# A change to a kernel

A Trainium2 kernel in raw Bass. Each change is traced through the code before it is run; then its result is given, and at the end why.

## The inputs

From the reference program:

~~~python
kernel_name = 'mk_gnn_preln_d4_gnn_r8_39b5a3'
~~~

The reference program's inputs, by name, type and shape:

~~~text
x: float32 [6250, 128]
src: int32 [106250]
dst: int32 [106250]
edge_attr_128: float32 [106250, 128]
edge_attr_128_n2: float32 [106250, 128]
edge_weight: float32 [106250]
L0_gnn_Wl1: float32 [128, 128]
L0_gnn_bl1: float32 [128]
L0_gnn_Wr1: float32 [128, 128]
L0_gnn_br1: float32 [128]
L0_gnn_att1: float32 [8, 16]
L0_gnn_bias1: float32 [128]
L0_gnn_Wl2: float32 [128, 64]
L0_gnn_bl2: float32 [64]
L0_gnn_Wr2: float32 [128, 64]
L0_gnn_br2: float32 [64]
L0_gnn_att2: float32 [1, 64]
L0_gnn_bias2: float32 [64]
L0_gnn_Wlin: float32 [64, 128]
L0_gnn_blin: float32 [128]
L1_gnn_W: float32 [128, 128]
L1_gnn_b: float32 [128]
L1_gnn_ln_gamma: float32 [128]
L1_gnn_ln_beta: float32 [128]
L2_gnn_W1: float32 [128, 128]
L2_gnn_b1: float32 [128]
L2_gnn_W2: float32 [128, 128]
L2_gnn_b2: float32 [128]
L2_gnn_g1: float32 [128]
L2_gnn_be1: float32 [128]
L2_gnn_W3: float32 [128, 128]
L2_gnn_b3: float32 [128]
L2_gnn_g2: float32 [128]
L2_gnn_be2: float32 [128]
L3_gnn_W_init: float32 [128, 128]
L3_gnn_W1: float32 [128, 128]
L3_gnn_b1: float32 [128]
L3_gnn_W2: float32 [128, 128]
L3_gnn_b2: float32 [128]
L3_gnn_W3: float32 [128, 128]
L3_gnn_b3: float32 [128]
~~~

## The kernel

This version passes the check below. Parts that the changes do not touch are left out, as marked.

~~~python
from contextlib import ExitStack
import numpy as np
import concourse.bass as bass
from concourse import mybir
ALU = mybir.AluOpType
ACT = mybir.ActivationFunctionType
F32 = mybir.dt.float32
I32 = mybir.dt.int32
BF16 = mybir.dt.bfloat16
AX_X = mybir.AxisListType.X
DVE = mybir.EngineType.DVE
PE = mybir.EngineType.PE
SP = mybir.EngineType.SP
POOL = mybir.EngineType.Pool
ACTE = mybir.EngineType.Activation
P = 128
N, D, E = 6250, 128, 106250
# ... lines 18 to 23 left out
GT = 4
RING = 4
DEEP = 12
# ... lines 27 to 31 left out
TILES = -(-((E + NB * (P - 1)) // P) // (GT * RING)) * GT * RING
GROUPS = TILES // GT
TCOL = -(-TILES // P)
TTAB = TCOL * P
# ... lines 36 to 38 left out
SLOPE = 0.2
NCH = 7
WMAX = D + 2 * H1 + 2
# ... lines 42 to 72 left out
        assert [s.num for s in self.pool] == list(self.ids)
# ... lines 74 to 91 left out
def wait(eng, sem, value):
    if not (isinstance(value, int) and value <= 0):
        eng.wait_ge(sem, value)
def pipeline(nc, pieces):
    most = max(late for _, late in pieces)
    def step(turn, u):
        for piece, late in pieces:
            slot = (u - late) % RING
            own = turn + (u - late - slot) // RING
            q = own * RING + slot
            if isinstance(q, int) and not 0 <= q < GROUPS:
                continue
            piece(q, slot, own)
    for t in range(GROUPS + most):
        step(t // RING, t % RING)
def gnn(nc, A, out):
    S = Sems(nc)
    ve, ac, pe, po, sp = nc.vector, nc.scalar, nc.tensor, nc.gpsimd, nc.sync
    with ExitStack() as ctx:
# ... lines 111 to 114 left out
        ident = sb("ident", [P, P])
        iota_row = sb("iota_row", [P, P])
        iota_col = sb("iota_col", [P, 1])
        ones = sb("ones", [P, P])
        real = sb("real", [P, P])
        before = sb("before", [P, P])
        beyond = sb("beyond", [P, GT, P])
        X = sb("X", [P, NB, D])
        ROOMS = sb("BUF", [P, 3 * NB, D])
        BUF = [ROOMS[:, i * NB:(i + 1) * NB, :] for i in range(3)]
        ACC = sb("ACC", [P, NB * WMAX])
        TABS = sb("TABS", [P, 8 * TTAB])
        LOCAL, WEIGHT, NEWSEG, KEY, TOTAL, LATER = (TABS[:, i * TTAB:(i + 1) * TTAB] for i in (0, 1, 3, 4, 5, 6))
# ... lines 128 to 136 left out
        attT = sb("attT", [P, H1])
# ... lines 138 to 143 left out
        G = sb("G", [P, RING, GT, D + H1])
        OH = sb("OH", [P, 2, GT, P])
# ... lines 146 to 148 left out
        bias = sb("bias", [P, D])
        gain = sb("gain", [P, D])
        att = sb("att", [P, D])
# ... lines 152 to 175 left out
        def psum(stack, name, shape):
            named[0] += 1
            return stack.enter_context(nc.psum_tensor(f"{name}_{named[0]}", shape, F32))
# ... lines 179 to 197 left out
        def wide(a, n=NB):
            return a.unsqueeze(1).broadcast_to([P, n, a.shape[1]])
# ... lines 200 to 377 left out
        def turned_round(number, starts):
# ... lines 379 to 397 left out
            for eng, kind, name, mine in ((sp, SP, "sync", range(0, CYCLE, 2)), (ac, ACTE, "scalar", range(1, CYCLE, 2))):
                at = first_block(eng, kind)
                settle(eng, name)
                for b in mine:
                    eng.dma_start(X[:, b, :], A["x"][bass.ds(at * P + b * P, P), :]).then_inc(S("x_loaded"), 16)
# ... lines 403 to 407 left out
        def tile_tables():
# ... lines 409 to 424 left out
            scaled = st[0][:, 40:40 + TCOL]
# ... lines 426 to 671 left out
        def dense(src, weight, dst, K=D, M=D, bias_of=None, scale=None, prepare=None, store=None,
# ... lines 673 to 681 left out
            with ExitStack() as ps:
# ... lines 683 to 719 left out
                def move(c, half):
# ... lines 721 to 730 left out
                    if store is not None:
                        sp.wait_ge(moved, c + 1)
                        settle(sp, "sync")
                        sp.dma_start(store.rearrange("(b p) d -> p b d", p=P)[:, at, :], to).then_inc(S("stored"), 16)
# ... lines 735 to 756 left out
                if store is not None:
                    sp.wait_ge(S("stored"), 16 * count)
            S.end_stage()
            begin()
        def two_dense(name, H, C, K, XL, XR, tab, rstd=None, blend=None):
            W = H * C
# ... lines 763 to 767 left out
            gap, inside = span[:, 0:H], span[:, H1:H1 + H]
# ... lines 769 to 773 left out
            with ExitStack() as ps:
# ... lines 775 to 779 left out
                def loads():
# ... lines 781 to 784 left out
                    sp.dma_start(att[:, 0:W], spread(A[f"L0_gnn_att{name}"].rearrange("h c -> (h c)"), W)
                                 ).then_inc(S("att"), 16)
                    sp.dma_start(attc[0:W, :], A[f"L0_gnn_att{name}"].rearrange("h (c a) -> (h c) a", a=1)
                                 ).then_inc(S("att"), 16)
                def store(c):
                    sp.wait_ge(S("moved"), 2 * c + 2)
                    settle(sp, "sync")
                    sp.dma_start(tab.rearrange("(b p) d -> p b d", p=P)[:, chunk(c)[1], :], XL[:, chunk(c)[1], :]
                                 ).then_inc(S("stored"), 16)
# ... lines 794 to 799 left out
                def mix(c):
# ... lines 801 to 811 left out
                    ve.tensor_tensor(m, m, wide(bias[:, 0:K], chunk(c)[0]), ALU.add).then_inc(S("mixed"), 1)
                def bend(c):
# ... lines 814 to 817 left out
                    ac.activation(POS[c % 2][:, 0:cols], MIX[c % 2][:, 0:cols], ACT.Relu).then_inc(S("bent"), 1)
# ... lines 819 to 830 left out
                def copy(c):
# ... lines 832 to 834 left out
                    ac.activation(XT[0:K, c % 2, 0:cols], tp[c % 2][0:K, 0:cols], ACT.Copy,
                                  bias=-1.0 if blend else 0.0).then_inc(S("copied"), 1)
# ... lines 837 to 859 left out
                def attention():
# ... lines 861 to 865 left out
                    ve.wait_ge(S("att"), 32)
# ... lines 867 to 902 left out
                sp.wait_ge(S("stored"), 16 * CHUNKS)
            S.end_stage()
        def meanwhile(row, width, steps):
            if row is not None:
                sp.dma_start(bias[:, 0:width], spread(row, width)).then_inc(S("row"), 16)
# ... lines 908 to 911 left out
        def blocks_of(engine, q):
            return nc.values_load_multi_w_load_instructions(
                BLOCK[0:1, bass.ds(q * GT, GT)], engines=(engine,), min_val=0, max_val=NB - 1,
                skip_runtime_bounds_check_because="a tile's block is a count of blocks, less one")[1]
# ... lines 916 to 926 left out
        def gathered(eng, q):
            eng.wait_ge(S(f"gathered{q % DEEP}"), 16 * GT * (q // DEEP + 1))
        def one_hot(tile, k, j, weighted=False):
# ... lines 930 to 992 left out
        def mixed_pass(xw, scale, result, ring_at, beside):
            meanwhile(*beside)
            RA = [at[:, r * CB * CB:(r + 1) * CB * CB, :].rearrange("p b d -> p (b d)") for at in ring_at for r in range(3)]
            R = G[:, :, :, :].rearrange("p r t d -> p (r t d)")[:, 0:RING * GT * D].rearrange(
# ... lines 997 to 1116 left out
        def three_passes(less_mean, rstd):
# ... lines 1118 to 1125 left out
            R = room[:, 0:deep_ring * GT * P].rearrange("p (r t d) -> p r t d", r=deep_ring, t=GT)
# ... lines 1127 to 1158 left out
            with ExitStack() as ps:
# ... lines 1160 to 1283 left out
                def hots(m):
# ... lines 1285 to 1287 left out
                    for j in range(GT):
                        last = one_hot(HOTS[m % 2], m % NEAR * GT, j, weighted=True)
                    last.then_inc(S("hot"), 1)
                def add_near(p, q):
                    m = p * NEAR + q
                    ve.wait_ge(S("near_summed"), m + 1)
                    blocks = blocks_of(DVE, q)
                    for j in range(GT):
                        at = rows[p][:, bass.ds(blocks[j], 1), :].rearrange("p a d -> p (a d)")
# ... lines 1297 to 1305 left out
                def finish(p, k):
# ... lines 1307 to 1312 left out
                    ve.tensor_tensor(t, rows[p][:, at, :].rearrange("p b d -> p (b d)"), DROW[m % 2][:, 0:blocks * P],
                                     ALU.mult).then_inc(S("scaled"), 1)
                    ve.wait_ge(S("scaled"), m + 1)
# ... lines 1316 to 1344 left out
                def copy_turned(c):
# ... lines 1346 to 1348 left out
                    ac.activation(XT[:, c % 2, 0:cols], turned[c % 2][:, 0:cols], ACT.Relu).then_inc(S("copied"), 1)
                def copy_hidden(c):
                    cols = chunk(c)[0] * P
                    ac.wait_ge(S("hidden"), c + 1)
                    ac.activation(HT[:, chunk(c)[2]], hidden[c % 2][:, 0:cols], ACT.Copy).then_inc(S("hidden_copied"), 1)
# ... lines 1354 to 1360 left out
                def store_rows(p, k):
# ... lines 1362 to 1366 left out
                def store_result(k):
# ... lines 1368 to 1370 left out
                    given = nc.values_load_multi_w_load_instructions(
                        GIVEN[0:1, b:b + len(whole)], engines=(ACTE,), min_val=0, max_val=CYCLE - 1,
                        skip_runtime_bounds_check_because="a block's place in the input")[1] if len(whole) else []
                    settle(ac, "scalar")
                    for i, to in zip(whole, given):
                        ac.dma_start(out[bass.ds(to * P, P), :], rows[2][:, i, :]).then_inc(S("stored"), 16)
                    if b + w == NB:
                        ac.dma_start(out[CYCLE * P:N, :], rows[2][0:LAST, CYCLE, :]).then_inc(S("stored"), 16)
                def shift_up(p, k):
# ... lines 1380 to 1383 left out
                    ac.activation(XT[:, m % 2, 0:cols], T[m % 2][:, 0:cols], ACT.Relu if p < 2 else ACT.Identity,
                                  bias=shifts[p]).then_inc(S("ready"), 1)
                def copy_loop(p, i):
# ... lines 1387 to 1389 left out
                    ac.activation(rows[p][:, at, :].rearrange("p b d -> p (b d)"), hidden[m % 2][:, 0:w * P], ACT.Copy
                                  ).then_inc(S("looped"), 1)
                def on_scalar():
                    load_dinv(0)
                    load_dinv(1)
                    for c in range(KS):
# ... lines 1396 to 1398 left out
                        if c >= 3:
                            store_rows(-1, c - 3)
                    copy_hidden(KS - 1)
                    for c in range(KS - 3, KS):
                        store_rows(-1, c)
                    for p in range(3):
                        for i in range(FREE_PARTS):
                            copy_loop(p, i)
                        for k in range(KS + 2):
# ... lines 1408 to 1410 left out
                            if k > 1 and p < 2:
                                store_rows(p, k - 2)
                            elif k > 1:
                                store_result(k - 2)
                    ac.wait_ge(S("stored"), 16 * NB)
# ... lines 1416 to 1422 left out
        def pair_pass(acc):
            PD, RD, HD, FREE = 10, 8, 6, 4
# ... lines 1425 to 1429 left out
            R = TABS[:, 3 * TTAB:3 * TTAB + RD * GT * D].rearrange("p (r t d) -> p r t d", r=RD, t=GT)
            four = G[:, :, :, :].rearrange("p r t d -> p (r t d)")[:, 0:4 * GT * P].rearrange(
                "p (r t e) -> p r t e", r=4, t=GT)
            HOTS = [four[:, i] for i in range(4)] + [OH[:, i] for i in range(2)]
            assert len(HOTS) == HD
# ... lines 1435 to 1439 left out
            with ExitStack() as ps:
                pre = [psum(ps, f"pre{i}", [P, GT, P]) for i in range(FREE)]
                sums = [psum(ps, f"sums{i}", [P, GT, P]) for i in range(FREE)]
                def gather_spots():
                    for g in range(SPOT_GROUPS):
                        wait(po, S("summed"), g - RD + 1)
                        settle(po, "pool")
                        for j in range(GT):
                            k = g * GT + j
                            po.indirect_dma_start(R[:, g % RD, j, :], None, table,
                                                  bass.IndirectOffsetOnAxis(ap=SPOT_SRC[:, k:k + 1], axis=0)
                                                  ).then_inc(S(f"gathered{g % RD}"), 16)
                def fetch_all(pairs):
                    cells = pairs.rearrange("(c p) d -> c p d", p=P)
                    for g in range(SPOT_GROUPS):
                        at = nc.values_load_multi_w_load_instructions(
                            START[0:1, bass.ds(g * GT, GT)], engines=(SP,), min_val=0, max_val=CELLS - 1,
# ... lines 1457 to 1459 left out
                        for j in range(GT):
                            sp.dma_start(PAIR[:, g % PD, j, :], cells[bass.ds(at[j], 1), :, :].rearrange("a p d -> p (a d)")
                                         ).then_inc(S(f"pair{g % PD}"), 16)
                def times_w(g, slot, turn):
# ... lines 1464 to 1466 left out
                    wait(pe, S("summed"), g - FREE + 1)
                    for j in range(GT):
                        m = pe.matmul(pre[g % FREE][:, j, :], PAIR[:, g % PD, j, 0:D], wmat[:, :], start=True, stop=True)
                    m.then_inc(S("pre_done"), 1)
                def sum_up(g, slot, turn):
# ... lines 1472 to 1476 left out
                    ve.tensor_tensor(rooms_of(g), pre[g % FREE][:, :, :], R[:, g % RD], ALU.add).then_inc(S("summed"), 1)
# ... lines 1478 to 1489 left out
                def hot(q, j):
                    if not 0 <= q < GROUPS:
                        return
                    if not j:
                        wait(ve, S("v_free"), q - HD + 1)
                    m = one_hot(HOTS[q % HD], q * GT, j)
                    if j == GT - 1:
                        m.then_inc(S("hot"), 1)
                def products(q, slot, turn):
                    rooms = nc.values_load_multi_w_load_instructions(
                        ROOM[0:1, bass.ds(q * GT, GT)], engines=(PE,), min_val=0, max_val=V_ROOMS - 1,
# ... lines 1501 to 1503 left out
                    wait(pe, S("added"), (q - FREE + 1) * GT)
                    for j in range(GT):
                        m = pe.matmul(sums[q % FREE][:, j, :], HOTS[q % HD][:, j, :],
                                      V[:, bass.ds(rooms[j], 1), :].rearrange("p a d -> p (a d)"), start=True, stop=True)
                    m.then_inc(S("v_free"), 1)
                def add_and_hots(u, slot, turn):
                    q = u - ADD_LATE
                    if q >= 0:
                        ve.wait_ge(S("v_free"), q + 1)
                        blocks = blocks_of(DVE, q)
                    for j in range(GT):
                        hot(u - BASE_LATE, j)
                        if q >= 0:
                            wait(ve, S("added"), q * GT + j)
                            at = acc[:, bass.ds(blocks[j], 1), :].rearrange("p a d -> p (a d)")
                            ve.tensor_tensor(at, at, sums[q % FREE][:, j, :], ALU.add).then_inc(S("added"), 1)
# ... lines 1520 to 1527 left out
                with sp.If(unsorted == 1):
                    fetch_all(pair_s)
                with sp.Else():
                    fetch_all(A["edge_pair"])
                gather_spots()
                for u in range(GROUPS + ADD_LATE):
                    for piece, late in ((times_w, 1), (sum_up, SUM_LATE), (gelu, SUM_LATE), (times_base, BASE_LATE),
                                        (products, PRODUCT_LATE)):
                        if piece is sum_up:
                            add_and_hots(u, 0, 0)
                        if 0 <= u - late < GROUPS:
                            piece(u - late, 0, 0)
                ve.wait_ge(S("added"), GROUPS * GT)
                sp.wait_ge(S("for_norms"), 16 * 8)
# ... lines 1542 to 1573 stand in the diff
                    wait(sp, S("oht"), q - 5)
                    settle(sp, "sync")
# ... lines 1576 to 1629 stand in the diff
                    n, g = q // 2, own[q // 2]
                    wait(sp, S("twins"), 2 * GT * (n - 1))
                    settle(sp, "sync")
                    rows = key_w[g * GT:(g + 1) * GT].rearrange("(a t) w e -> a t w e", a=1)
                    sp.dma_start(KEYS[:, n % 2], rows[:, :, 0].broadcast_to([P, GT, P])).then_inc(S(f"keys{n % 2}"), 16)
                    sp.dma_start(WROW[:, n % 2], rows[:, :, 1]).then_inc(S(f"keys{n % 2}"), 16)
                def spread_weights(q, slot, turn):
                    if q % 2 or q // 2 >= len(own):
# ... lines 1638 to 1645 stand in the diff
                    if q == 2 * len(own):
                        put_aside()
                    if q // 2 >= len(own):
                        return
                    n, g = q // 2, own[q // 2]
                    ve.wait_ge(S(f"keys{n % 2}"), 32 * (n // 2 + 1))
                    ve.wait_ge(S("wspread"), n + 1)
                    for j in range(GT // 2 * (q % 2), GT // 2 * (q % 2 + 1)):
# ... lines 1654 to 1660 stand in the diff
                                                later_mask[:, 0:GT - j, :], ALU.is_equal, ALU.mult,
                                                accum_out=LATER[:, k:k + 1]).then_inc(S("twins"), 1)
                def put_aside():
                    cols = slice(own[0] * GT, (own[-1] + 1) * GT)
                    ve.wait_ge(S("twins"), 2 * GT * len(own))
                    ve.scalar_tensor_tensor(LATER[:, cols], LOCAL[:, cols], float(P), LATER[:, cols],
                                            ALU.is_ge, ALU.add).then_inc(S("aside"), 1)
                    ve.wait_ge(S("aside"), 1)
                    ve.scalar_tensor_tensor(LATER[:, cols], LOCAL[:, cols], 0.0, LATER[:, cols],
                                            ALU.is_lt, ALU.add).then_inc(S("aside"), 1)
                    ve.wait_ge(S("aside"), 2)
                    done = 2
                    middle = (own[0] + own[-1] + 1) // 2
                    for s, e, i in ((own[0], middle, 0), (middle, own[-1] + 1, 1)):
                        ve.copy_predicated(PLACE[:, s * GT:e * GT].rearrange("p (g t) -> p g t", t=GT),
                                           LATER[:, s * GT:e * GT].bitcast(I32).rearrange("p (g t) -> p g t", t=GT),
                                           ASIDE[:, i * GT:(i + 1) * GT].unsqueeze(1).broadcast_to([P, e - s, GT])
                                           ).then_inc(S("aside"), 1)
                        done += 1
                    ve.wait_ge(S("aside"), done)
                def fill_one(q, slot, turn):
                    if q % 3 == 0 and units_left:
                        fill(1)
                    b = q - ONES_FROM
                    if half or not 0 <= b < HEAVY:
                        return
                    assert not units_left
                    if b == 0:
# ... lines 1689 to 1695 stand in the diff
                def store_rows(q, slot, turn):
# ... lines 1697 to 1721 stand in the diff
            L = TILES * H
            run = ACC[:, 0:L]
            opens, closes = (BUF[i][:, :, :].rearrange("p b d -> p (b d)").bitcast(BF16)[:, 0:L] for i in (2, 1))
            pieces = 5 if H > 1 else 2
            size, room = L // pieces, 3 * 512
            assert L % 2 == 0 and L % pieces == 0 and size <= room
            ends = st[0]
            row = st[1]
            begin()
            in_dram = head_d[0:P * L].rearrange("(c n) -> c n", c=P)
            W = H * C
            beside = BUF[2][:, :, :].rearrange("p b d -> p (b d)")[:, L // 2:]
            parts = -(-NB * W // beside.shape[1])
            def own_logits():
                most = -(-NB // parts)
                for low in range(0, NB, most):
# ... lines 1738 to 1740 left out
                    go(ve, lambda: ve.tensor_tensor(z, XL[:, at, :], XR[:, at, :], ALU.add))
                    go(ve, lambda: ve.scalar_tensor_tensor(z, z, SLOPE, z, ALU.mult, ALU.max))
                    go(ve, lambda: ve.tensor_tensor(z, z, wide(att[:, 0:W], n), ALU.mult))
                    go(ve, lambda: ve.tensor_reduce(self_l[:, at, :], z.rearrange("p b (h c) -> p b h c", h=H), AX_X, ALU.add))
# ... lines 1745 to 1762 left out
            def put_pens(pens):
                for n, (flip, full, k) in enumerate(turns):
# ... lines 1765 to 1771 left out
                    ac.activation(pens[:, n % 2, 0:size], given, ACT.Copy, **more).then_inc(S("pens"), 1)
            def carried(flip, lines):
                last = run[:, 0:1] if flip else run[:, L - 1:L]
                go(ve, lambda: ve.tensor_reduce(ends[:, 1:2], sums_of_pens[flip], AX_X, ALU.add))
# ... lines 1776 to 1778 left out
                for n in range(2):
                    go(pe, lambda: pe.matmul(lines[0:1, n * P:(n + 1) * P], ends[:, n:n + 1], ident[:, :],
# ... lines 1781 to 1793 left out
                go(pe, lambda: pe.matmul(lines[:, 2 * P:2 * P + 1], carry, ones[0:1, 0:1], start=True, stop=True))
# ... lines 1795 to 1822 left out
            with ExitStack() as ps:
                pens = psum(ps, "pens", [P, 2, room])
                lines = psum(ps, "lines", [P, 3 * P])
# ... lines 1826 to 1829 left out
        def gat_sums(acc, H, C, weights):
            W = H * C
            WA = W + 2 * H + weights
            WIDE = max(WA, D + 2 * H1)
            TH = GT * H
            RHS = BUF[2][:, :, :].rearrange("p b d -> p (b d)")[:, 0:RING * GT * WIDE].rearrange(
                "p (r t w) -> p r t w", r=RING, t=GT)
            at = -(-RING * GT * WIDE // P)
            HOT = BUF[2][:, at:at + RING * GT, :].rearrange("p (r t) d -> p r t d", r=RING)
            at += RING * GT
            MX = BUF[2][0:TH, at:at + RING, :]
            DIF = BUF[2][:, at + RING:at + 2 * RING, 0:TH].rearrange("p r (t h) -> p r t h", h=H)
            by_group = head_d[0:H * TILES * P].rearrange("(h g t e) -> g t h e", h=H, t=GT, e=P)
            whole, R, LOGIT = ring(W, H)
            with ExitStack() as ps:
                mcol = [psum(ps, f"mcol{i}", [P, 4 * P]) for i in range(2)]
                sums = [psum(ps, f"asum{i}", [P, GT, 2 * P]) for i in range(2)]
                adder = Adder(acc, sums, WA, "summed")
                def fetch_max(q, slot, turn):
                    wait(sp, S("mcol"), q - RING + 1)
                    settle(sp, "sync")
                    if H == 1:
                        sp.dma_start(MX[:, slot, :], by_group[q, :, 0, :]).then_inc(S(f"max{slot}"), 16)
                    else:
                        for t in range(GT):
                            sp.dma_start(MX[t * H:(t + 1) * H, slot, :], by_group[q, t]).then_inc(S(f"max{slot}"), 16)
                def fetch_rows(q, slot, turn):
                    wait(sp, S("rows"), 2 * (q - RING + 1))
                    settle(sp, "sync")
                    sp.dma_start(whole[:, slot, :], kept_d[bass.ds(q, 1), :, 0:GT * (W + H)]
                                 .rearrange("a p w -> p (a w)")).then_inc(S(f"got{slot}"), 16)
                def turn_max(q, slot, turn):
                    pe.wait_ge(S(f"max{slot}"), 16 * (1 if H == 1 else GT) * (turn + 1))
                    wait(pe, S("mfirst"), q - 1)
                    m = pe.matmul(mcol[slot % 2][:, 0:TH], MX[:, slot, :], ident[0:TH, 0:TH], start=True, stop=True)
# ... lines 1865 to 1867 left out
                def hots(q, slot, turn):
                    wait(ac, S("summed"), q - RING + 1)
                    for j in range(GT):
                        ac.activation(HOT[:, slot, j, :], iota_row[:, :], ACT.Abs, scale=-1.0,
                                      bias=LOCAL[:, bass.ds(q * GT + j, 1)]).then_inc(S("gap"), 1)
                def exps(q, slot, turn):
                    ac.wait_ge(S("dif"), q + 1)
                    ac.activation(RHS[:, slot, :, W:W + H], DIF[:, slot], ACT.Exp).then_inc(S("exp"), 1)
                    ac.wait_ge(S("gap"), (q + 1) * GT)
                    ac.activation(HOT[:, slot], HOT[:, slot], ACT.Relu, scale=-1.0, bias=1.0
                                  ).then_inc(S("hot"), 1)
                def weight_column(q, slot, turn):
                    if weights:
                        ve.tensor_copy(RHS[:, slot, :, W + 2 * H], WEIGHT[:, bass.ds(q * GT, GT)]
                                       ).then_inc(S("weighted"), 1)
                def less_max(q, slot, turn):
                    ve.wait_ge(S("mcol"), q + 1)
                    ve.wait_ge(S(f"got{slot}"), 16 * (turn + 1))
                    ve.tensor_tensor(DIF[:, slot], by_head(LOGIT[:, slot, :]), by_head(mcol[slot % 2][:, 0:TH]),
                                     ALU.subtract).then_inc(S("dif"), 1)
                def first_max(q, slot, turn):
                    ve.tensor_tensor(RHS[:, slot, :, W + H:W + 2 * H], by_head(mcol[slot % 2][:, 0:TH]),
                                     NEWSEG[:, bass.ds(q * GT, GT)].unsqueeze(2).broadcast_to([P, GT, H]), ALU.mult
                                     ).then_inc(S("mfirst"), 1)
                def rows(q, slot, part):
                    ve.wait_ge(S("exp"), q + 1)
                    half = slice(part * GT // 2, (part + 1) * GT // 2)
                    ve.tensor_tensor(RHS[:, slot, half, 0:W].rearrange("p t (h c) -> p t h c", h=H),
                                     R[:, slot, half, 0:W].rearrange("p t (h c) -> p t h c", h=H),
# ... lines 1897 to 1902 left out
                def products(q, slot, turn):
# ... lines 1904 to 1906 left out
                    if weights:
                        pe.wait_ge(S("weighted"), q + 1)
# ... lines 1909 to 1931 left out
                ve.memset(ACC[:, 0:NB * WA], 0.0).then_inc(S("cleared"), 1)
                if WIDE > WA:
                    ve.memset(RHS[:, :, :, WA:WIDE], 0.0).then_inc(S("padded"), 1)
                pipeline(nc, [(fetch_max, 0), (fetch_rows, 1), (turn_max, 2), (ve_step(less_max), 2),
# ... lines 1936 to 1938 left out
                ve.wait_ge(S("added"), GROUPS * GT)
            S.end_stage()
        def gat_layer(name, H, C, K, tab, XL, XR, rstd=None, blend=None):
            W = H * C
            half = int(name) - 1
            WA = W + 2 * H + half
            acc = ACC[:, 0:NB * WA].rearrange("p (b w) -> p b w", b=NB)
            self_l, m_e, m_all, c_e, c_s = (st[i][:, 0:NB * H].rearrange("p (b h) -> p b h", h=H)
                                            for i in (3, 0, 1, 2, 4))
            two_dense(name, H, C, K, XL, XR, tab, rstd, blend)
            gat_logits(tab, XR, H, C, half)
            merge(MERGES[half][1])
            edge_max(H, C, XL, XR, self_l)
# ... lines 1952 to 1954 left out
            sp.dma_start(bias[:, 0:W], spread(A[f"L0_gnn_bias{name}"], W)).then_inc(S("bias_row"), 16)
# ... lines 1956 to 1972 left out
        def into_layer_1(acc, c_e, c_s):
# ... lines 1974 to 1977 left out
            EXP2, POS2, JOIN, Z = ([room[:, 8 * half + (2 * i + n) * full:8 * half + (2 * i + n + 1) * full] for n in range(2)]
                                   for i in range(4))
            XT = OH[:, :, :, :].rearrange("p r t d -> p r (t d)")
            XT2 = G[:, :, :, :].rearrange("p r t d -> p r (t d)")
# ... lines 1982 to 1991 left out
            with ExitStack() as ps:
                tp = [psum(ps, f"tp{i}", [P, CB * P]) for i in range(2)]
                lin = [psum(ps, f"lin{i}", [P, CB * P]) for i in range(2)]
                tp2 = [psum(ps, f"tq{i}", [P, CB * P]) for i in range(2)]
                out_w = [psum(ps, f"out{i}", [P, CB, P]) for i in range(2)]
                def loads():
# ... lines 1998 to 2000 left out
                    sp.dma_start(att[:, :], spread(A["L1_gnn_ln_gamma"], D)).then_inc(S("for_layer_1"), 16)
                    sp.dma_start(wbias_l[:, :], spread(A["L1_gnn_ln_beta"], D)).then_inc(S("for_layer_1"), 16)
                def mix(c):
                    blocks, at = chunk(c)
                    wait(ve, S("bent"), 2 * (c - 1))
                    for j in range(blocks):
                        b = c * CB + j
                        part = MIX[c % 2][:, j * C2:(j + 1) * C2]
                        ve.scalar_tensor_tensor(part, acc[:, b, 0:C2], shares[0][:, b:b + 1], bias[:, 0:C2], ALU.mult, ALU.add
# ... lines 2010 to 2016 left out
                def bend(c):
# ... lines 2018 to 2021 left out
                    ac.activation(POS[c % 2][:, 0:cols], MIX[c % 2][:, 0:cols], ACT.Relu).then_inc(S("bent"), 1)
# ... lines 2023 to 2034 left out
                def copy(c):
# ... lines 2036 to 2038 left out
                    ac.activation(XT[0:C2, c % 2, 0:cols], tp[c % 2][0:C2, 0:cols], ACT.Copy, bias=-1.0).then_inc(S("copied"), 1)
# ... lines 2040 to 2046 left out
                def bend_again(c):
# ... lines 2048 to 2051 left out
                    ac.activation(POS2[c % 2][:, 0:cols], lin[c % 2][:, 0:cols], ACT.Relu).then_inc(S("bent_again"), 1)
# ... lines 2053 to 2084 left out
                def copy_again(c):
# ... lines 2086 to 2088 left out
                    ac.activation(XT2[:, c % 2, 0:cols], tp2[c % 2][:, 0:cols], ACT.Copy).then_inc(S("copied_again"), 1)
# ... lines 2090 to 2099 left out
                def scale(c):
                    at = chunk(c)[1]
                    ve.tensor_tensor(accn[:, at, :], B1[:, at, :], tall(var[:, at]), ALU.mult).then_inc(S("scaled"), 1)
                def store(c):
                    at = chunk(c)[1]
                    sp.wait_ge(S("scaled"), c + 1)
                    settle(sp, "sync")
                    sp.dma_start(table.rearrange("(b p) d -> p b d", p=P)[:, at, :], accn[:, at, :]).then_inc(S("stored"), 16)
# ... lines 2108 to 2156 left out
                sp.wait_ge(S("stored"), 16 * CHUNKS)
                sp.wait_ge(S("for_layer_1"), 32)
                end()
        def into_pair_pass():
# ... lines 2161 to 2163 left out
            Y, Z = ([room[:, (2 * i + n) * full:(2 * i + n + 1) * full] for n in range(2)] for i in range(2))
# ... lines 2165 to 2173 left out
            with ExitStack() as ps:
# ... lines 2175 to 2211 left out
                def copy(c):
# ... lines 2213 to 2215 left out
                    ac.activation(XT[:, c % 2, 0:cols], tp[c % 2][:, 0:cols], ACT.Copy).then_inc(S("copied"), 1)
# ... lines 2217 to 2222 left out
                def move(c):
                    blocks, at = chunk(c)
                    ac.wait_ge(S("product"), c + 1)
                    ac.activation(B1[:, at, :], out_w[c % 2][:, 0:blocks, :], ACT.Copy).then_inc(S("moved"), 1)
                def scale(c):
# ... lines 2228 to 2231 left out
                    m.then_inc(S("scaled"), 1)
                def store(c):
                    at = chunk(c)[1]
                    sp.wait_ge(S("scaled"), c + 1)
                    settle(sp, "sync")
                    sp.dma_start(table.rearrange("(b p) d -> p b d", p=P)[:, at, :], B1[:, at, :]).then_inc(S("stored"), 16)
# ... lines 2238 to 2266 left out
                sp.wait_ge(S("stored"), 16 * CHUNKS)
                end()
        def two_norms(rows, halves):
            XT = OH[:, :, :, :].rearrange("p r t d -> p r (t d)")
            Y = [b.rearrange("p b d -> p (b d)") for b in (B0, B1)]
            shift, gamma, beta = ([span[:, 3 * i + j:3 * i + j + 1] for i in range(2)] for j in range(3))
            parts = st[0][:, 0:6 * CHUNKS].rearrange("p (c n) -> p c n", c=CHUNKS)
            both, mean, var, less_mean = st[1][:, 0:2], st[1][:, 0:1], st[1][:, 1:2], st[1][:, 2:3]
# ... lines 2275 to 2277 left out
            with ExitStack() as ps:
# ... lines 2279 to 2316 left out
                def copy_turned(c):
# ... lines 2318 to 2320 left out
                    ac.activation(XT[:, c % 2, 0:cols], turned[c % 2][:, 0:cols], ACT.Copy).then_inc(S("copied"), 1)
# ... lines 2322 to 2358 left out
                def bend(i, c):
                    y = Y[i][:, chunk(c)[2]]
                    ac.activation(y, y, ACT.Gelu, scale=gamma[i], bias=beta[i]).then_inc(S("bent"), 1)
# ... lines 2362 to 2421 left out
EDGES = {"src": (0, TAIL, 0), "dst": (FRONT, TAIL, NPAD), "edge_weight": (0, TAIL, 0)}
TURNED = ["L2_gnn_W1", "L2_gnn_W2", "L2_gnn_W3"]
def kernel(**inputs):
# ... lines 2425 to 2431 left out
    for name, value in inputs.items():
# ... lines 2433 to 2438 left out
        if name in EDGES:
            front, tail, fill = EDGES[name]
# ... lines 2441 to 2447 left out
~~~

## The check

Each version is built for the chip and then run in the instruction-level simulator with its race detector on. The run must end, and the outputs must be finite and agree with the reference within bounds. A version can fail by a data race, a semaphore race, a deadlock, NaN or inf, wrong values, a read of memory that it has not written, or a refusal by the build. The simulator fills memory that was never written with NaN and refuses most reads of bytes that still belong to an earlier tile.

## Change 1, to the kernel above

~~~diff
--- before.py
+++ after.py
@@ -1542,32 +1542,36 @@
             S.end_stage()
         def gat_logits(tab, XR, H, C, half):
             W = H * C
-            area = BUF[2][:, :, :]
-            Z = area[0:W, 0:3 * GT, :].rearrange("p (r t) e -> p r (t e)", r=3)
-            LOC = area[:, 3 * GT:6 * GT, :].rearrange("p b e -> p (b e)").bitcast(BF16).rearrange(
-                "p (r t e) -> p r t e", r=6, t=GT)
-            KEYS = area[:, 6 * GT:8 * GT, :].rearrange("p (r t) d -> p r t d", r=2)
-            WROW = area[0:1, 8 * GT:10 * GT, :].rearrange("p (r t) d -> p r t d", r=2)
-            JUNK = area[:, 10 * GT:11 * GT + GT // 2, :].rearrange("p b d -> p (b d)").bitcast(BF16).rearrange(
-                "p (r t d) -> p r t d", r=3, t=GT)
             TH = GT * H
             runs = 1 if H == 1 else GT
-            LROW = area[0:TH, 12 * GT - 2:12 * GT + 1, :]
-            OHT = G[:, :, :, :].rearrange("p r t d -> p (r t d)")[:, 0:4 * GT * P].rearrange(
+            FREE, HD, LD = 4, 6, 8
+            LEAKY_LATE, TURN_LATE, ROWS_LATE = 5, 6, 9
+            area = BUF[2][:, :, :]
+            LOC = area[:, 0:3 * GT, :].rearrange("p b e -> p (b e)").bitcast(BF16).rearrange(
+                "p (r t e) -> p r t e", r=6, t=GT)
+            KEYS = area[:, 3 * GT:5 * GT, :].rearrange("p (r t) d -> p r t d", r=2)
+            WROW = area[0:1, 5 * GT:7 * GT, :].rearrange("p (r t) d -> p r t d", r=2)
+            JUNK = area[:, 7 * GT:8 * GT + GT // 2, :].rearrange("p b d -> p (b d)").bitcast(BF16).rearrange(
+                "p (r t d) -> p r t d", r=3, t=GT)
+            LROW = [area[P // 4 * (i % 4):P // 4 * (i % 4) + TH, 8 * GT + 2 + i // 4, :] for i in range(LD)]
+            SMALL = area[:, 10 * GT:12 * GT, :].rearrange("p b e -> p (b e)")[:, 0:2 * GT * W].rearrange(
+                "p (r x) -> p r x", r=2)
+            four = G[:, :, :, :].rearrange("p r t d -> p (r t d)")[:, 0:4 * GT * P].rearrange(
                 "p (r t e) -> p r t e", r=4, t=GT)
+            OHT = [four[:, i] for i in range(4)] + [OH[:, i] for i in range(2)]
+            assert len(OHT) == HD
             own = range(NEAR + SEGMENTS[half][0], NEAR + SEGMENTS[half][1])
             by_group = head_d[0:H * TILES * P].rearrange("(h g t e) -> g t h e", h=H, t=GT, e=P)
             whole = ACC[:, 0:DEEP * GT * (W + H)].rearrange("p (r x) -> p r x", r=DEEP)
             R = whole[:, :, 0:GT * W].rearrange("p r (t w) -> p r t w", t=GT)
             LOGIT = whole[:, :, GT * W:]
-            tail = ACC[:, DEEP * GT * (W + H):DEEP * GT * (W + H) + GT * W]
-            XRB = [OH[:, 0, :, 0:W], OH[:, 1, :, 0:W], tail.rearrange("p (t w) -> p t w", t=GT)]
+            weighted = ACC[:, DEEP * GT * (W + H):DEEP * GT * (W + H) + GT * W].rearrange("p (t w) -> p t w", t=GT)
             with ExitStack() as ps:
-                picked = [psum(ps, f"picked{i}", [P, GT * P]) for i in range(4)]
-                both = [psum(ps, f"lcol{i}", [P, 4 * P]) for i in range(2)]
-                lcol, lrow = ([b[:, i * 2 * P:(i + 1) * 2 * P] for b in both] for i in range(2))
+                picked = [psum(ps, f"picked{i}", [P, GT * P]) for i in range(FREE)]
+                lrows = psum(ps, "lrow", [P, 4 * P])
+                lrow = [lrows[P // 4 * i:P // 4 * i + TH, i * P:(i + 1) * P] for i in range(4)]
                 later_mask = psum(ps, "later_mask", [P, GT, P])
-                wspread = psum(ps, "wspread", [P, GT, P])
+                wspread = [psum(ps, f"wspread{i}", [P, GT, P]) for i in range(2)]
                 def gather_rows(q, slot, turn):
                     gather(tab, R, W, q, lambda: wait(po, S(f"kept{q % DEEP}"), 16 * (q // DEEP)))
                 def fetch_locals(q, slot, turn):
@@ -1576,54 +1580,51 @@
                     sp.dma_start(LOC[:, q % 6], local_d[q * GT:(q + 1) * GT].rearrange("(a t) e -> a t e", a=1)
                                  .broadcast_to([P, GT, P])).then_inc(S(f"locals{q % 6}"), 16)
                 def turned_hots(q, slot, turn):
-                    ve.wait_ge(S(f"locals{q % 6}"), 16 * (q // 6 + 1))
-                    wait(ve, S("picked"), q - 3)
-                    ve.tensor_scalar(OHT[:, slot], LOC[:, q % 6], iota_col[:, 0:1], None, ALU.is_equal
-                                     ).then_inc(S("oht"), 1)
-                def copy_blocks(q, slot, turn):
-                    wait(ac, S("picked"), q - 2)
-                    blocks = blocks_of(ACTE, q)
-                    for j in range(GT):
-                        m = ac.activation(XRB[q % 3][:, j, :], XR[:, bass.ds(blocks[j], 1), 0:W].rearrange(
-                            "p a d -> p (a d)"), ACT.Copy)
-                    m.then_inc(S("blocks"), 1)
+                    ac.wait_ge(S(f"locals{q % 6}"), 16 * (q // 6 + 1))
+                    wait(ac, S("picked"), q - HD + 1)
+                    ac.activation(OHT[q % HD], LOC[:, q % 6], ACT.Abs, scale=-1.0, bias=iota_col[:, 0:1]
+                                  ).then_inc(S("gap"), 1)
+                    ac.wait_ge(S("gap"), q + 1)
+                    ac.activation(OHT[q % HD], OHT[q % HD], ACT.Relu, scale=-1.0, bias=1.0).then_inc(S("oht"), 1)
                 def pick(q, slot, turn):
-                    wait(pe, S("leaky"), q - 3)
+                    blocks = blocks_of(PE, q)
+                    wait(pe, S("weighed"), q - FREE + 1)
                     pe.wait_ge(S("oht"), q + 1)
-                    pe.wait_ge(S("blocks"), q + 1)
                     gathered(pe, q)
                     for j in range(GT):
-                        z = picked[slot][0:W, j * P:(j + 1) * P]
-                        pe.matmul(z, XRB[q % 3][:, j, :], OHT[:, slot, j, :], start=True, stop=False)
-                        m = pe.matmul(z, R[:, q % DEEP, j, :], ident[:, :], start=False, stop=True)
+                        z = picked[q % FREE][:, j * W:(j + 1) * W]
+                        pe.matmul(z, OHT[q % HD][:, j, :], XR[:, bass.ds(blocks[j], 1), 0:W].rearrange("p a d -> p (a d)"),
+                                  start=True, stop=False)
+                        m = pe.matmul(z, ident[:, :], R[:, q % DEEP, j, :], start=False, stop=True)
                     m.then_inc(S("picked"), 1)
                 def scale_down(q, slot, turn):
                     ac.wait_ge(S("picked"), q + 1)
-                    wait(ac, S("weighed"), q - 2)
-                    ac.activation(Z[:, q % 3], picked[slot][0:W, :], ACT.Copy, scale=SLOPE).then_inc(S("scaled"), 1)
+                    wait(ac, S("leaky"), q - 1)
+                    ac.activation(SMALL[:, q % 2], picked[q % FREE][:, 0:GT * W], ACT.Copy, scale=SLOPE
+                                  ).then_inc(S("scaled"), 1)
                 def leaky(q, slot, turn):
-                    z = Z[:, q % 3]
+                    z = picked[q % FREE][:, 0:GT * W]
                     ve.wait_ge(S("scaled"), q + 1)
-                    ve.tensor_tensor(z, z, picked[slot][0:W, :], ALU.max).then_inc(S("leaky"), 1)
+                    ve.tensor_tensor(z, z, SMALL[:, q % 2], ALU.max).then_inc(S("leaky"), 1)
                 def weigh(q, slot, turn):
-                    pe.wait_ge(S("leaky"), q + 1)
-                    wait(pe, S("lcopied"), q - 1)
-                    for j in range(GT):
-                        m = pe.matmul(lcol[slot % 2][:, j * H:(j + 1) * H], Z[:, q % 3, j * P:(j + 1) * P], attT[0:W, 0:H],
-                                      start=True, stop=True)
-                    m.then_inc(S("weighed"), 1)
-                def copy_logits(q, slot, turn):
-                    ac.wait_ge(S("weighed"), q + 1)
-                    ac.activation(LOGIT[:, q % DEEP, :], lcol[slot % 2][:, 0:TH], ACT.Copy).then_inc(S("logit"), 1)
+                    ve.wait_ge(S("leaky"), q + 1)
+                    wait(ve, S("logits"), q)
+                    ve.tensor_tensor(weighted, picked[q % FREE][:, 0:GT * W].rearrange("p (t w) -> p t w", t=GT),
+                                     wide(att[:, 0:W], GT), ALU.mult).then_inc(S("weighed"), 1)
+                def add_up(q, slot, turn):
+                    ve.wait_ge(S("weighed"), q + 1)
+                    wait(ve, S(f"kept{q % DEEP}"), 16 * (q // DEEP))
+                    ve.tensor_reduce(LOGIT[:, q % DEEP, :], weighted.rearrange("p t (h c) -> p (t h) c", h=H), AX_X, ALU.add
+                                     ).then_inc(S("logits"), 1)
                 def turn_logits(q, slot, turn):
-                    pe.wait_ge(S("logit"), q + 1)
-                    wait(pe, S("lcopied"), q - 1)
-                    m = pe.matmul(lrow[slot % 2][0:TH, 0:P], LOGIT[:, q % DEEP, :], ident[:, :], start=True, stop=True)
-                    m.then_inc(S("lrow"), 1)
+                    pe.wait_ge(S("logits"), q + 1)
+                    wait(pe, S("lcopied"), q - 3)
+                    pe.matmul(lrow[q % 4], LOGIT[:, q % DEEP, :], ident[:, :], start=True, stop=True
+                              ).then_inc(S("lrow"), 1)
                 def copy_rows(q, slot, turn):
                     ac.wait_ge(S("lrow"), q + 1)
-                    wait(ac, S(f"stored{q % 3}"), 16 * runs * (q // 3))
-                    ac.activation(LROW[:, q % 3, :], lrow[slot % 2][0:TH, 0:P], ACT.Copy).then_inc(S("lcopied"), 1)
+                    wait(ac, S(f"stored{q % LD}"), 16 * runs * (q // LD))
+                    ac.activation(LROW[q % LD], lrow[q % 4], ACT.Copy).then_inc(S("lcopied"), 1)
                 def fetch_keys(q, slot, turn):
                     if q % 2 or q // 2 >= len(own):
                         return
@@ -1638,8 +1639,8 @@
                         return
                     n = q // 2
                     pe.wait_ge(S(f"keys{n % 2}"), 32 * (n // 2 + 1))
-                    wait(pe, S("twins"), 2 * GT * n)
-                    pe.matmul(wspread[:, :, :].rearrange("p t e -> p (t e)"), ones[0:1, :],
+                    wait(pe, S("twins"), 2 * GT * (n - 1))
+                    pe.matmul(wspread[n % 2][:, :, :].rearrange("p t e -> p (t e)"), ones[0:1, :],
                               WROW[:, n % 2].rearrange("p t e -> p (t e)"), start=True, stop=True
                               ).then_inc(S("wspread"), 1)
                 def twins(q, slot, turn):
@@ -1654,7 +1655,7 @@
                         k, at = g * GT + j, 2 * (n * GT + j)
                         wait(ve, S("twins"), at - 2)
                         ve.scalar_tensor_tensor(JUNK[:, at % 3, 0:j + 1, :], KEYS[:, n % 2, 0:j + 1, :], KEY[:, k:k + 1],
-                                                wspread[:, 0:j + 1, :], ALU.is_equal, ALU.mult,
+                                                wspread[n % 2][:, 0:j + 1, :], ALU.is_equal, ALU.mult,
                                                 accum_out=TOTAL[:, k:k + 1]).then_inc(S("twins"), 1)
                         wait(ve, S("twins"), at - 1)
                         ve.scalar_tensor_tensor(JUNK[:, (at + 1) % 3, j:GT, :], KEYS[:, n % 2, j:GT, :], KEY[:, k:k + 1],
@@ -1689,7 +1690,7 @@
                         ac.wait_ge(filled, 16 * (len(UNIT_LIST) + 1))
                     ac.dma_start(adj[b // CB, :, LIGHT + b, b % CB * P:(b % CB + 1) * P], ident[:, :]).then_inc(filled, 16)
                 def keep(q, slot, turn):
-                    sp.wait_ge(S("logit"), q + 1)
+                    sp.wait_ge(S("logits"), q + 1)
                     settle(sp, "sync")
                     sp.dma_start(kept_d[bass.ds(q, 1), :, 0:GT * (W + H)].rearrange("a p w -> p (a w)"),
                                  whole[:, q % DEEP, :]).then_inc(S(f"kept{q % DEEP}"), 16)
@@ -1697,25 +1698,26 @@
                     sp.wait_ge(S("lcopied"), q + 1)
                     settle(sp, "sync")
                     if H == 1:
-                        sp.dma_start(by_group[q, :, 0, :], LROW[:, q % 3, :]).then_inc(S(f"stored{q % 3}"), 16)
+                        sp.dma_start(by_group[q, :, 0, :], LROW[q % LD]).then_inc(S(f"stored{q % LD}"), 16)
                     else:
                         for t in range(GT):
-                            sp.dma_start(by_group[q, t], LROW[t * H:(t + 1) * H, q % 3, :]
-                                         ).then_inc(S(f"stored{q % 3}"), 16)
+                            sp.dma_start(by_group[q, t], LROW[q % LD][t * H:(t + 1) * H, :]
+                                         ).then_inc(S(f"stored{q % LD}"), 16)
                 ve.tensor_copy(later_mask[:, :, :], beyond[:, :, :]).then_inc(S("masked"), 1)
                 ve.wait_ge(S("masked"), 1)
                 if not half:
                     places_in_adjacency()
-                pipeline(nc, [(gather_rows, 0), (fetch_locals, 0), (fetch_keys, 2), (fill_one, 0), (copy_blocks, 0),
-                              (turned_hots, 1), (pick, 1), (scale_down, 2), (leaky, 3), (twins, 4), (weigh, 4), (copy_logits, 4),
-                              (turn_logits, 5), (spread_weights, 3), (copy_rows, 5), (keep, 5), (store_rows, 6)])
+                pipeline(nc, [(gather_rows, 0), (fetch_locals, 0), (fetch_keys, 2), (fill_one, 0), (turned_hots, 1),
+                              (pick, 2), (scale_down, LEAKY_LATE), (leaky, LEAKY_LATE), (weigh, LEAKY_LATE), (add_up, LEAKY_LATE), (twins, 5),
+                              (turn_logits, TURN_LATE), (spread_weights, 3), (copy_rows, ROWS_LATE), (keep, TURN_LATE),
+                              (store_rows, ROWS_LATE + 1)])
                 po.wait_ge(S("aside"), 4)
                 po.wait_ge(filled, 16 * (len(UNIT_LIST) + 1 + HEAVY))
                 merge(MERGES[half][0])
                 for s in range(DEEP):
                     sp.wait_ge(S(f"kept{s}"), 16 * (-(-(GROUPS - s) // DEEP)))
-                for s in range(3):
-                    sp.wait_ge(S(f"stored{s}"), 16 * runs * (-(-(GROUPS - s) // 3)))
+                for s in range(LD):
+                    sp.wait_ge(S(f"stored{s}"), 16 * runs * (-(-(GROUPS - s) // LD)))
             S.end_stage()
         def edge_max(H, C, XL, XR, self_l):
             chunks = P // H
~~~

### Trace

1. Hunks in order.
- Buffers: `Z` goes. `LOC`, `KEYS`, `WROW`, `JUNK` move down inside `BUF[2]`. `LROW` becomes 8 pieces on four partition starts. `SMALL` is new. `OHT` grows to 6 slots (4 in `G`, 2 in `OH`). `XRB` goes, and its ACC tail becomes `weighted`.
- PSUM: `picked` x4, one `lrow` bank in four quadrants, `later_mask`, `wspread` x2.
- `turned_hots` moves from DVE to ACT (new sem `gap`); `copy_blocks` and sem `blocks` go.
- `pick` takes the one-hot as stationary and XR by a PE register; the output is [edge, W].
- `leaky` works in PSUM; `weigh` and `add_up` run on DVE (`weighed`, `logits`); `copy_logits` goes.
- `turn_logits`, `copy_rows`, `spread_weights`, `twins`, `keep`, `store_rows`: new rings and counts.
- Pipeline lates and the final waits change.

2. Space in `BUF[2]`, GT=4. LOC is blocks 0-11, KEYS 12-19, WROW 20-27, JUNK 28-33, LROW 34 and 35, SMALL 40-47 (2·4·W ≤ 1024 floats = 8 blocks). The old layout ended at 12·GT+1 = 49, so all fits and nothing overlaps. JUNK: 6·128 floats = 1536 bf16 = 3·4·128. The ACC tail keeps its old length, GT·W.

3. Is TH ≤ 32, as `P // 4 * (i % 4) + TH` needs? NB=49 gives TILES = 880 (878 rounded up to 16). `edge_max` asserts `size <= room`: 880·H/5 ≤ 1536, so H ≤ 8 and TH ≤ 32. The last piece ends at 96+32 = 128 at most.

4. PSUM: 4+1+1+2 = 8 banks, and the old count was 4+2+1+1 = 8. A `picked` tile is 512 floats, one bank.

5. The shared `lrow` bank: PE writes quadrant q%4 while ACT may read another quadrant. Is that a collision? The Trainium skill's PSUM page says different quadrants of one bank run clean, and `start=True` clears bits only in the quadrants written. Reuse: `wait(pe, S("lcopied"), q - 3)` means copies 0..q-4 are done, exactly the former user of quadrant q%4. For q=4 it waits for 1, copy 0. A column tile at 0/32/64/96 with M=TH ≤ 32 is legal by the TensorE page. ACT copies from partition 32·(q%4) to 32·((q%8)%4), the same start.

6. `turned_hots`: |iota − loc|, then relu(1 − gap). For integer locals this gives 1 on equality and 0 elsewhere. Between the two activations stands `ac.wait_ge(S("gap"), q + 1)`. Slot reuse `q - HD + 1`: for q=6 it waits picked ≥ 1, pick 0. LOC reuse: `oht >= q-5` at q=6 is 1, so slot 0 has been read by both activations' time. Mixed bf16 input, fp32 output and a [P,1] bias are ordinary for ACT.

7. `pick`: stationary [node, edge], moving XR [node, W], out [edge, W]; then ident.T @ R adds R in the same columns. The start for j+1 clears the bank's bits, but group j has ended and its data stays. For q=4, `weighed >= 1` covers the last reader of bank 0, since `weigh(0)` follows `leaky(0)`, which follows `scale_down(0)`. XR's dynamic slice has the form that `copy_blocks` used.
The removed wait on `blocks` guarded only XRB, which is gone.

8. `scale_down`/`leaky`: SMALL slot q%2 is overwritten after `leaky >= q-1`, so leaky(q-2) has finished reading. `leaky` takes one PSUM and one SBUF input and writes fp32 PSUM, allowed. It writes z only after `scaled >= q+1`, so ACT has finished reading that bank. Other ACT reads and PE writes are on other `picked` banks.

9. `weigh`/`add_up`: `att` is filled in `two_dense` (`S("att")` waited at 32) and `own_logits` still uses it afterwards. One PSUM input. `weighted` is reused after `logits >= q`, and `add_up` waits on `weighed`. The sum over c gives column t·H+h, the order the old lcol had. `(t h)` merges because weighted is contiguous.

10. LOGIT slot, 12 deep. `add_up(12)` waits kept0 ≥ 16, so the DMA of keep(0) has read it. Does PE's `turn_logits(0)` also precede that write? No direct wait exists. The chain runs add_up(12) ← weighed ← leaky ← scaled ← picked of 12, and pick(12), at step 14, stands on PE after turn_logits(0), at step 6. The TensorE page says MATMULs complete in program order, so the read is finished.
Gather of q+12 waits kept(q), which follows logits(q) and therefore pick(q)'s read of R.

11. Twins: 8 increments per n. `wspread[n%2]` is rewritten after `2*GT*(n-1)`, meaning twins of n-2 are done. At n=2 that is 8. KEYS and WROW use the same bound. Each twins op has one PSUM tensor input.

12. LROW ring of 8: `copy_rows(8)` waits `stored0 >= 16*runs`, and each store adds 16·runs. Final counts use ceil((GROUPS−s)/8). GROUPS=220: slot 0 gets 28, slot 4 gets 27, which agrees.

13. Deadlock? At step u, SP's `fetch_keys(u-2)`, u=2n+2, waits for twins(2n-3), which run at step u on DVE. DVE then needs scale_down(u-5), same step on ACT, and pick(u-5), step u-3. ACT before it needs locals(u-1), issued by SP at step u-1. Twins n-2 needs keys from step u-4 and wspread from u-3. The `add_up` wait needs keep(u-17), step u-11. Nothing needs SP's later pieces of step u.
PE: pick(u-2) needs weigh(u-6), step u-1; spread at 2n+3 needs twins of step 2n+2; turn_logits(u-6) needs copy_rows(u-10), step u-1. ACT: copy_rows(u-9) needs lrow from step u-3 and store(u-17), step u-7. The last trip drains: most is 10, so store_rows(219) runs at step 229.

14. Semaphore count: five more `stored`, plus `gap`, less `blocks`. The pool's size is in lines left out. The bodies of `fill`, `places_in_adjacency` and `merge` are unseen too; the diff leaves their area accesses unknown, though the old layout filled all 49 blocks.

15. Weighing: no fault found on any buffer, count or ordering. The riskiest new access is the shared `lrow` bank; `wait(pe, S("lcopied"), q - 3)` and the quadrant separation close it. The remaining doubt is a builder rule on partition 96 or the semaphore pool. The forecast is a pass.

Verdict before the run: it passes the check (chance of passing: 84 in 100).

### Result

The version passed the check. It also gave the right result on a Trainium2 chip.

## Why change 1 passed

A near version failed with a data race:

~~~text
PsumBankConflict: PSUM bank conflict (core 0): Activation READ(lrow_20) and the earlier PE WRITE(lrow_20) both use PSUM bank 4, partitions 0-31, and nothing orders them: the earlier instruction is PE instruction #270 and engine Activation is only synchronized with PE instructions through #261.
Prior Instruction I-2672 :  PE Matmult wait:S[pool26]>=2 out=[dt.float32@lrow_20_set+128:[[512, 32], [1, 128]]] in=[dt.float32@ident_set:[[128, 128], [1, 128]], dt.float32@ACC_set+1056:[[7154, 128], [1, 32]]] start_tensor_calc=True stop_tensor_calc=True tile_size=(128, 32) tile_position=(0, 0)  update:S[pool29]++1
[cut]
~~~

From that version to this one (the hunks that bear on the fault; 3 others are left out):

~~~diff
--- before.py
+++ after.py
@@ -1570,5 +1570,5 @@
                 picked = [psum(ps, f"picked{i}", [P, GT * P]) for i in range(FREE)]
                 lrows = psum(ps, "lrow", [P, 4 * P])
-                lrow = [lrows[:, i * P:(i + 1) * P] for i in range(4)]
+                lrow = [lrows[P // 4 * i:P // 4 * i + TH, i * P:(i + 1) * P] for i in range(4)]
                 later_mask = psum(ps, "later_mask", [P, GT, P])
                 wspread = [psum(ps, f"wspread{i}", [P, GT, P]) for i in range(2)]
@@ -1620,10 +1620,10 @@
                     pe.wait_ge(S("logits"), q + 1)
                     wait(pe, S("lcopied"), q - 3)
-                    pe.matmul(lrow[q % 4][0:TH, 0:P], LOGIT[:, q % DEEP, :], ident[:, :], start=True, stop=True
+                    pe.matmul(lrow[q % 4], LOGIT[:, q % DEEP, :], ident[:, :], start=True, stop=True
                               ).then_inc(S("lrow"), 1)
                 def copy_rows(q, slot, turn):
                     ac.wait_ge(S("lrow"), q + 1)
                     wait(ac, S(f"stored{q % LD}"), 16 * runs * (q // LD))
-                    ac.activation(LROW[:, q % LD, :], lrow[q % 4][0:TH, 0:P], ACT.Copy).then_inc(S("lcopied"), 1)
+                    ac.activation(LROW[q % LD], lrow[q % 4], ACT.Copy).then_inc(S("lcopied"), 1)
                 def fetch_keys(q, slot, turn):
                     if q % 2 or q // 2 >= len(own):
~~~

The riskiest place is the single `lrow` bank that all four turn slots share. Apart from the wait for its own input, `turn_logits(q)` has only `wait(pe, S("lcopied"), q - 3)`, so PE may write up to three slots ahead of the `copy_rows` that ACT is reading. That wait protects reuse of one slot, not the rest of the bank.

`lrow = [lrows[P // 4 * i:P // 4 * i + TH, i * P:(i + 1) * P] for i in range(4)]` keeps this legal: with TH at 32, each slot has its own quadrant. The Trainium skill's PSUM page states the deciding rule: two engines collide on one bank × 32-partition quadrant, even at different columns, while different quadrants run clean.

The near version put every slot at partitions 0-31 through `lrow[q % 4][0:TH, 0:P]`, apart only by column. Its message shows a PE write at `lrow_20_set+128`, which is slot 1, with `pool26` at 2 or more, and an Activation read in bank 4, partitions 0-31. ACT was synchronized with PE only through #261, and the write is #270. The pair is likely `turn_logits(1)` and `copy_rows(0)`, which waits for `lrow` 1; the reader's instruction is cut off.

Before the change, two `both` banks alternated and `lcopied` was awaited at `q - 1`, so PE never wrote the `lrow` bank being read.

The trace in hindsight. The forecast was right. Step 5 decided it: it asked whether PE may write one quadrant while ACT reads another, and closed that with the quadrant rule and the reuse wait (`q=4` waits for 1). The near version's run bears out exactly that choice. Step 14 named what rests on left-out code: the semaphore pool, and the bodies of `fill`, `places_in_adjacency` and `merge`. The check's pass settles that the build accepts partition 96 and that the semaphore pool suffices. The correct result on a Trainium2 chip supports the quadrant placement there. No chip run of the near version is shown.

To carry over. When several slots of a PE-to-ACT ring are packed into one PSUM bank, check that slots which may be in use at once lie in different 32-partition quadrants; separate columns and a slot-reuse wait do not prevent the collision.
